# A change to a kernel

A Trainium2 kernel in Tile. Each change is traced through the code before it is run; then its result is given, and at the end why.

## The kernel

This version passes the check below. Parts that the changes do not touch are left out, as marked.

~~~python
from contextlib import ExitStack
import concourse.bass as bass
import concourse.tile as tile
from concourse import mybir
from concourse.masks import make_identity
from concourse._compat import with_exitstack
F32 = mybir.dt.float32
BF = mybir.dt.bfloat16
I32 = mybir.dt.int32
AF = mybir.ActivationFunctionType
ALU = mybir.AluOpType
AX = mybir.AxisListType
PSUM = bass.MemoryType.PSUM
DRAM = bass.MemoryType.DRAM
EPS = 1e-5
def split_edges(n_edges):
    for p in range(128, 0, -1):
        if n_edges % p == 0:
            return p, n_edges // p
@with_exitstack
def general_path(
    ctx: ExitStack,
# ... lines 23 to 34 left out
):
    nc = tc.nc
    P = 128
    N, D = x.shape
    E, A = edge_attr.shape
    L, R = weights.shape[:2]
    NT = (N + P - 1) // P
    NP = NT * P
    K = R * NP
    HI = K // P
    NLAST = N - (NT - 1) * P
    EP, ET = split_edges(E)
    S = P - 1
    T = 4 * ((E // S + 1 + 3) // 4)
    ROWS = T * S + 1
    A1 = A + 1
    W = A + 3
    PAD = float(K + 1)
    DC = D // P
    NB = (R + 1) * DC
    const = ctx.enter_context(tc.tile_pool(name="const", bufs=1))
    dram = ctx.enter_context(tc.tile_pool(name="dram", bufs=1, space=DRAM))
    table = dram.tile([ROWS, W], F32, name="table")
    attr_t = dram.tile([A1, T * P], F32, name="attr_t")
    sums = dram.tile([K, D], F32, name="sums")
    x_mid = [dram.tile([N, D], F32, name=f"x_mid{l}") for l in range(L - 1)]
    def unordered(ins, group, reason):
        tc.declare_no_dep(ins.ins, group=group, reason=reason)
        tc.add_to_no_dep_group(group, ins.ins)
    def after_all(ins, earlier):
        for e in earlier:
            tc.add_manual_dep(ins.ins, e.ins.name, mybir.DependencyInfo(
                mybir.DependencyClass.Sync, mybir.DependencyReason.DATA))
    ident = const.tile([P, P], F32, name="ident")
    make_identity(nc, ident)
    ident_b = const.tile([P, P], BF, name="ident_b")
    nc.vector.tensor_copy(ident_b, ident)
    iota_f = const.tile([P, P], F32, name="iota_f")
    nc.gpsimd.iota(iota_f, pattern=[[1, P]], base=0, channel_multiplier=0,
                   allow_small_or_imprecise_dtypes=True)
    rel = const.tile([P, P], F32, name="rel")
    nc.gpsimd.iota(rel, pattern=[[1, P]], base=0, channel_multiplier=-1,
                   allow_small_or_imprecise_dtypes=True)
    row_f = const.tile([P, 1], F32, name="row_f")
    nc.gpsimd.iota(row_f, pattern=[[1, 1]], base=0, channel_multiplier=1,
                   allow_small_or_imprecise_dtypes=True)
    before = const.tile([P, P], F32, name="before")
    nc.vector.tensor_scalar(before, rel, 0.0, None, op0=ALU.is_gt)
    after = const.tile([P, P], F32, name="after")
    nc.vector.tensor_scalar(after, rel, 0.0, None, op0=ALU.is_lt)
    shift = const.tile([P, P], F32, name="shift")
    nc.vector.tensor_scalar(shift, rel, 1.0, None, op0=ALU.is_equal)
    ones = const.tile([P, P], F32, name="ones")
    nc.vector.memset(ones, 1.0)
    b_sb = const.tile([1, L, D], F32, name="b_sb")
    nc.scalar.dma_start(b_sb, biases[None, :, :])
    ew_sb = const.tile([A1, D], F32, name="ew_sb")
    nc.scalar.dma_start(ew_sb[:A, :], edge_w)
    nc.scalar.dma_start(ew_sb[A:A1, :], edge_b[None, :])
    x0 = const.tile([P, NT, D], F32, name="x0")
# ... lines 95 to 99 left out
    inv = const.tile([P, HI], F32, name="inv")
    src_i = const.tile([P, T], I32, name="src_i")
    seg = const.tile([P, T], F32, name="seg")
    row_i = const.tile([P, T], I32, name="row_i")
    GA = 8
    with tc.tile_pool(name="keys", bufs=1) as keys, tc.tile_pool(name="hot", bufs=3) as hot, \
            tc.tile_pool(name="hist", bufs=1, space=PSUM) as hist_p:
        zero = keys.tile([P, 2048], F32, name="zero")
# ... lines 108 to 114 left out
        pad = keys.tile([P, W], F32, name="pad")
# ... lines 116 to 121 left out
        dst_i = keys.tile([EP, ET], I32, name="dst_i")
        nc.sync.dma_start(dst_i, dst.rearrange("(p t) -> p t", p=EP))
        typ_i = keys.tile([EP, ET], I32, name="typ_i")
        nc.sync.dma_start(typ_i, edge_type.rearrange("(p t) -> p t", p=EP))
        src_e = keys.tile([EP, ET], I32, name="src_e")
        nc.sync.dma_start(src_e, src.rearrange("(p t) -> p t", p=EP))
        lo_i = keys.tile([EP, ET], I32, name="lo_i")
        nc.vector.tensor_scalar(lo_i, dst_i, P - 1, None, op0=ALU.bitwise_and)
        hi_i = keys.tile([EP, ET], I32, name="hi_i")
        nc.vector.tensor_scalar(hi_i, dst_i, 7, None, op0=ALU.arith_shift_right)
        lo = keys.tile([EP, ET], BF, name="lo")
        nc.vector.tensor_copy(lo, lo_i)
        hi = keys.tile([EP, ET], BF, name="hi")
        nc.vector.scalar_tensor_tensor(hi, typ_i, float(NT), hi_i, op0=ALU.mult, op1=ALU.add)
        meta = keys.tile([EP, ET, 3], F32, name="meta")
        nc.vector.memset(meta[:, :, 0], 1.0)
        key = keys.tile([EP, ET], F32, name="key")
        nc.vector.scalar_tensor_tensor(key, typ_i, float(NP), dst_i, op0=ALU.mult, op1=ALU.add)
        nc.vector.tensor_scalar(meta[:, :, 1], key, 1.0, None, op0=ALU.add)
        nc.vector.tensor_copy(meta[:, :, 2], src_e)
        iota_b = keys.tile([P, HI if HI > P else P], BF, name="iota_b")
        nc.gpsimd.iota(iota_b, pattern=[[1, iota_b.shape[1]]], base=0, channel_multiplier=0,
                       allow_small_or_imprecise_dtypes=True)
        before_b = keys.tile([P, P], BF, name="before_b")
        nc.vector.tensor_copy(before_b, before)
        def one_hots(t0, g):
            oh_lo = hot.tile([EP, GA, P], BF, name="oh_lo")
            nc.vector.tensor_tensor(oh_lo[:, :g], iota_b[:EP, None, :P].to_broadcast([EP, g, P]),
                                    lo[:, t0:t0 + g, None].to_broadcast([EP, g, P]), op=ALU.is_equal)
            oh_hi = hot.tile([EP, GA, HI], BF, name="oh_hi")
            nc.vector.tensor_tensor(oh_hi[:, :g], iota_b[:EP, None, :HI].to_broadcast([EP, g, HI]),
                                    hi[:, t0:t0 + g, None].to_broadcast([EP, g, HI]), op=ALU.is_equal)
            return oh_lo, oh_hi
        count_p = hist_p.tile([P, HI], F32, name="count_p")
# ... lines 156 to 161 left out
        count = keys.tile([P, HI], F32, name="count")
        nc.vector.tensor_copy(count, count_p)
        least1 = keys.tile([P, HI], F32, name="least1")
        nc.vector.tensor_scalar(least1, count, 1.0, None, op0=ALU.max)
        nc.vector.reciprocal(inv, least1)
        run_a = keys.tile([P, HI], F32, name="run_a")
        run_b = keys.tile([P, HI], F32, name="run_b")
# ... lines 169 to 175 left out
        first_p = hist_p.tile([P, HI], F32, name="first_p")
        nc.tensor.matmul(first_p, before, count, start=True, stop=False)
        nc.tensor.matmul(first_p, ones, cur, start=False, stop=True)
        first = keys.tile([P, HI], F32, name="first")
        nc.vector.tensor_copy(first, first_p)
        used_p = hist_p.tile([P, HI], F32, name="used_p")
        nc.tensor.matmul(used_p, ident, first, start=True, stop=False, skip_group_check=True)
        place = keys.tile([EP, ET], F32, name="place")
        puts = []
        place_i = keys.tile([EP, ET], I32, name="place_i")
        with tc.tile_pool(name="rank", bufs=3) as rank, \
                tc.tile_pool(name="rank_p", bufs=2, space=PSUM) as rank_p:
            for t0 in range(0, ET, GA):
                g = min(GA, ET - t0)
                rec = rank.tile([EP, GA, W], F32, name="rec", bufs=4)
# ... lines 191 to 194 left out
                for h0 in range(0, g, 4):
                    h = min(4, g - h0)
                    row_p = rank_p.tile([P, 4, P], F32, name="row_p")
# ... lines 198 to 201 left out
                    lo_t = rank.tile([P, 4, P], F32, name="lo_t")
                    nc.vector.tensor_scalar(lo_t[:, :h, :EP], row_p[:, :h, :EP], row_f, None,
                                            op0=ALU.is_equal)
                    same = rank.tile([EP, 4, P], BF, name="same")
# ... lines 206 to 210 left out
                    for i0 in range(0, h, 2):
                        n = min(2, h - i0)
                        at_p = rank_p.tile([EP, 2, HI], F32, name="at_p")
                        for i in range(i0, i0 + n):
                            used = rank.tile([P, HI], F32, name="used", bufs=4)
# ... lines 216 to 223 left out
                        mine = rank.tile([EP, 2, HI], F32, name="mine")
# ... lines 225 to 235 left out
    with tc.tile_pool(name="prep1", bufs=1) as prep1, tc.tile_pool(name="prep", bufs=3) as prep, \
            tc.tile_pool(name="prep_p", bufs=2, space=PSUM) as prep_p:
        key1 = prep1.tile([P, T], F32, name="key1")
        for t0 in range(0, T, GA):
            g = min(GA, T - t0)
            rec = prep.tile([P, GA, W], F32, name="rec_s")
# ... lines 242 to 246 left out
            turned = prep.tile([A1, GA, P], F32, name="turned")
            for h0 in range(0, g, 4):
                h = min(4, g - h0)
                turn_p = prep_p.tile([A1, 4, P], F32, name="turn_p")
# ... lines 251 to 255 left out
        begins = prep1.tile([P, T, 2], F32, name="begins")
        for c0 in range(0, T, 512):
            c1 = min(T, c0 + 512)
            prev_p = prep_p.tile([P, 512], F32, name="prev_p")
# ... lines 260 to 262 left out
            seg_p = prep_p.tile([P, 512], F32, name="prev_p")
# ... lines 264 to 266 left out
        nowhere = prep1.tile([P, 1], F32, name="nowhere")
        nc.vector.tensor_scalar(nowhere, row_f, PAD, None, op0=ALU.add)
        minus = prep1.tile([P, 1], F32, name="minus")
        nc.vector.tensor_scalar(minus, nowhere, 1.0, -1.0, op0=ALU.add, op1=ALU.mult)
        done = prep1.tile([P, 1], F32, name="done")
        nc.vector.tensor_scalar(done, row_f, 0.0, None, op0=ALU.is_gt)
        for c0 in range(0, T, 200):
            c1 = min(T, c0 + 200)
            to_p = prep_p.tile([P, 200, 2], F32, name="to_p")
            for t0 in range(c0, c1, 4):
                h = min(4, c1 - t0)
                oh = prep.tile([P, 4, P], F32, name="oh_seg")
# ... lines 279 to 283 left out
            to = prep.tile([P, 200, 2], F32, name="to")
            nc.vector.tensor_copy(to[:, :c1 - c0], to_p[:, :c1 - c0])
            row_s = prep.tile([P, 200], F32, name="row_s")
# ... lines 287 to 290 left out
    state = ctx.enter_context(tc.tile_pool(name="state", bufs=1))
    x_sb = state.tile([P, NT, D], F32, name="x_sb")
    edge = ctx.enter_context(tc.tile_pool(name="edge", bufs=3))
    wpool = ctx.enter_context(tc.tile_pool(name="wpool", bufs=1))
    node = ctx.enter_context(tc.tile_pool(name="node", bufs=1))
    eps = const.tile([P, 1], F32, name="eps")
    nc.vector.memset(eps, EPS)
    def edge_phase(l, x_rows, readers):
        with tc.tile_pool(name=f"edge_p{l}", bufs=3, space=PSUM) as edge_p:
            last, puts = None, []
            for t0 in range(0, T, 2):
                if t0 % GA == 0:
                    g = min(GA, T - t0)
                    at = edge.tile([A1, GA, P], F32, name="at", bufs=2)
                    nc.sync.dma_start(at[:, :g, :].rearrange("a g p -> a (g p)"),
                                      attr_t[:, t0 * P:(t0 + g) * P])
                xs = edge.tile([P, 2, D], F32, name="xs", bufs=2)
                ew_p = edge_p.tile([P, 2, D], F32, name="ew_p")
# ... lines 309 to 314 left out
                oh = edge.tile([P, 2, P], F32, name="oh")
                nc.vector.tensor_tensor(oh, iota_f[:, None, :].to_broadcast([P, 2, P]),
                                        seg[:, t0:t0 + 2, None].to_broadcast([P, 2, P]), op=ALU.is_equal)
                prod = edge.tile([P, 2, D], F32, name="prod", bufs=2)
                nc.vector.tensor_mul(prod, ew_p, xs)
                msg = edge.tile([P, 2, D], F32, name="msg", bufs=2)
                nc.scalar.activation(msg, prod, AF.Relu)
                sum_p = edge_p.tile([P, 2, D], F32, name="sum_p")
# ... lines 323 to 329 left out
                res = edge.tile([P, 2, D], F32, name="res", bufs=2)
# ... lines 331 to 340 left out
    def load_weights(l):
        w_sb = wpool.tile([P, NB, D], F32, name="w_sb")
        nc.scalar.dma_start(w_sb[:, :R * DC, :], weights[l].rearrange("r (c p) e -> p (r c) e", p=P))
        nc.scalar.dma_start(w_sb[:, R * DC:, :], roots[l].rearrange("(c p) e -> p c e", p=P))
        return w_sb
    def node_phase(l, w_sb, x_in, x_out, puts):
        loads = []
        rows = sums.rearrange("(r c p) d -> c p r d", r=R, p=P)
        with tc.tile_pool(name=f"node_p{l}", bufs=2, space=PSUM) as node_p:
            for c in range(NT):
                n = P if c < NT - 1 else NLAST
                h = node.tile([P, R, D], F32, name="h", bufs=2)
                loads.append(nc.sync.dma_start(h, rows[c]))
                after_all(loads[-1], puts)
                hs = node.tile([P, R, D], F32, name="hs")
                nc.vector.tensor_mul(hs, h, inv[:, c::NT, None].to_broadcast([P, R, D]))
                t_p = node_p.tile([P, NB, P], F32, name="t_p")
                for k in range(NB):
                    r, d = divmod(k, DC)
                    block = hs[:, r, d * P:(d + 1) * P] if r < R else x_in[:, c, d * P:(d + 1) * P]
                    nc.tensor.transpose(t_p[:, k, :], block, ident)
                t_s = node.tile([P, NB, P], F32, name="t_s")
                nc.scalar.activation(t_s[:, :NB // 2], t_p[:, :NB // 2], AF.Copy)
                nc.vector.tensor_copy(t_s[:, NB // 2:], t_p[:, NB // 2:])
                o_p = node_p.tile([P, D], F32, name="o_p")
                for k in range(NB):
                    nc.tensor.matmul(o_p, t_s[:, k, :], w_sb[:, k, :], start=(k == 0), stop=False)
                nc.tensor.matmul(o_p, ones[0:1, :], b_sb[:, l, :], start=False, stop=True)
                nc.vector.scalar_tensor_tensor(x_sb[:, c, :], o_p, 0.0, x_in[:, c, :],
                                               op0=ALU.max, op1=ALU.add)
                if x_out is not None:
                    nc.scalar.dma_start(x_out[c * P:c * P + n, :], x_sb[:n, c, :])
                    continue
                y = node.tile([P, D], F32, name="y")
                nc.vector.tensor_add(y, x_sb[:, c, :], x0[:, c, :])
                stats = node.tile([P, nc.vector.BN_STATS_DIM], F32, name="stats")
                nc.vector.bn_stats(stats, y)
                mv = node.tile([P, nc.vector.BN_AGGR_DIM], F32, name="mv")
                nc.vector.bn_aggr(mv, stats)
                std = node.tile([P, 1], F32, name="std")
                nc.scalar.activation(std, mv[:, 1:2], AF.Sqrt, bias=eps)
                rstd = node.tile([P, 1], F32, name="rstd")
                nc.vector.reciprocal(rstd, std)
                o_s = node.tile([P, D], F32, name="o_s", bufs=2)
                nc.vector.tensor_scalar(o_s, y, mv[:, 0:1], rstd, op0=ALU.subtract, op1=ALU.mult)
                nc.sync.dma_start(out[c * P:c * P + n, :], o_s[:n, :])
        return loads
# ... lines 388 to 393 left out
def ordered_path(ctx, tc, x, attr_laid, A, weights, roots, biases, edge_w, edge_b, out, src, src_i, seg, place_i, consts, x_root,
                 first_rows, node_i):
    nc = tc.nc
    P = 128
    N, D = x.shape
    E = src.shape[0]
    L, R = weights.shape[:2]
    NT = (N + P - 1) // P
    T = (E + P - 1) // P
    T -= T % -2
    U = T // 2
    assert OCT * A == P
    DC = D // P
    WK = R * WIN
    AHEAD = 9
# ... lines 409 to 415 left out
            reach.append((lo % RING, hi % RING))
        else:
            reach.append((0, RING - 1))
    ident, ones, iota_w, ew_sb, seed = consts
    dram = ctx.enter_context(tc.tile_pool(name="dram_o", bufs=1, space=DRAM))
    x_mid = [dram.tile([N + P, D], F32, name=f"x_mid{l}") for l in range(L - 1)]
    big = ctx.enter_context(tc.tile_pool(name="big", bufs=1))
    src_r = big.tile(list(src_i.shape), I32, name="src_r")
    src_e = big.tile([P, 2 * FIRST], I32, name="src_e")
    came = big.tile([P, 2 * FIRST, P], F32, name="came")
    came_i = came.bitcast(I32)
    full_ones = big.tile([P, P], BF, name="full_ones")
    nc.vector.memset(full_ones, 1.0)
    bias = big.tile([PARTS, 2, D], BF, name="bias")
    scratch = came.rearrange("p t e -> p (t e)")
    left, rows_of = scratch[:, :D], scratch[:, D:2 * D]
    row, is_row = scratch[:, 2 * D:2 * D + 1], scratch[:, 2 * D + 1:2 * D + 1 + PARTS]
    part = big.tile([P, D], BF, name="part")
    nc.vector.tensor_copy(row, node_i)
    nc.vector.memset(rows_of, 0.0)
    for k in range(PARTS):
        rest = seed[:, 0, :] if k == 0 else left
        nc.vector.tensor_scalar(is_row[:, k:k + 1], row, float(k), None, op0=ALU.is_equal)
        nc.vector.tensor_copy(part, rest)
        nc.vector.tensor_sub(left, rest, part)
        nc.vector.scalar_tensor_tensor(rows_of, part, is_row[:, k:k + 1], rows_of, op0=ALU.mult, op1=ALU.add)
    for i in range(2):
        nc.vector.tensor_copy(bias[:, i, :], rows_of[:PARTS, :])
    x_all = big.tile([P, NT, D], F32, name="x_all")
    acc = big.tile([P, DC + 1, R, ASIDE + 2 * P + WIN], F32, name="acc")
    inv = big.tile([P, NT, R], F32, name="inv")
    zero = big.tile([P, 1], F32, name="zero_o")
    nc.vector.memset(zero, 0.0)
    eps = big.tile([P, 1], F32, name="eps")
    nc.vector.memset(eps, EPS)
    for c in range(DC + 1):
        if c < DC // 2:
            nc.vector.memset(acc[:, c], 0.0)
        else:
            nc.scalar.activation(acc[:, c].rearrange("p r n -> p (r n)"),
                                 zero.to_broadcast([P, R * (ASIDE + 2 * P + WIN)]), AF.Copy)
    nc.vector.memset(x_all[:, NT - 1, :], 0.0)
    for rows_of in x_mid:
        nc.scalar.dma_start(rows_of[N - P:N, :], x_all[:, NT - 1, :])
    edge = ctx.enter_context(tc.tile_pool(name="edge", bufs=2))
    rows = ctx.enter_context(tc.tile_pool(name="rows", bufs=ROWS))
    wpool = ctx.enter_context(tc.tile_pool(name="wpool", bufs=1))
    o_pool = ctx.enter_context(tc.tile_pool(name="o_p", bufs=1, space=PSUM))
    r_pool = ctx.enter_context(tc.tile_pool(name="r_p", bufs=1, space=PSUM))
    at_groups = list(dict.fromkeys(u // GROUP for u in order))
    def first_of(p, n):
        return p == 0 or order[p - 1] // n != order[p] // n
    def last_of(p, n):
        return p == U - 1 or order[p + 1] // n != order[p] // n
    def opens(u):
        p = order.index(u)
        return p == 0 or span_of[order[p - 1]] != span_of[u]
    def closes(u):
        p = order.index(u)
        return p == U - 1 or span_of[order[p + 1]] != span_of[u]
    def load_x(c0):
        n = min(6, NT - 1 - c0)
        if n > 0:
            nc.scalar.dma_start(x_all[:, c0:c0 + n, :], x[c0 * P:(c0 + n) * P, :].rearrange("(c p) d -> p c d", p=P))
        if c0 + 6 >= NT - 1:
            last = N - (NT - 1) * P
            nc.scalar.dma_start(x_all[:last, NT - 1, :], x[N - last:, :])
    def load_root(l):
        r_sb = wpool.tile([P, DC, D], F32, name="r_sb")
        nc.sync.dma_start(r_sb, roots[l].rearrange("(c p) e -> p c e", p=P))
        b_sb = wpool.tile([P, D], F32, name="b_sb")
        nc.sync.dma_start(b_sb, biases[l:l + 1, :].to_broadcast([P, D]))
        return r_sb, b_sb
    def load_at(g):
        at = edge.tile([P, GROUP // 2, P], F32, name="at", bufs=3)
        nc.sync.dma_start(at.rearrange("p q e -> p (q e)"), attr_laid[g])
        return at
    def find_rows():
        mine = src_i[:, 2 * order[0]:2 * (order[0] + FIRST)]
        for to, of, there in ((src_r, src_i, N + P), (src_e, mine, N)):
            nc.vector.tensor_scalar(to, of, float(P), float(there), op0=ALU.is_lt, op1=ALU.mult)
            nc.vector.scalar_tensor_tensor(to, of, float(-P), to, op0=ALU.add, op1=ALU.add)
    def find_came():
        e = 2 * P * order[0]
        nc.scalar.dma_start(came_i.rearrange("p t e -> p (t e)"),
                            src[e:e + 2 * FIRST * P][None, :].to_broadcast([P, 2 * FIRST * P]))
        for t in range(2 * FIRST):
            nc.vector.tensor_scalar(came[:, t, :], came_i[:, t, :], node_i[:, 0:1], None, op0=ALU.is_equal)
    def layer(l, r_sb, b_sb, ats, early, pools):
        h_pool = pools.enter_context(tc.tile_pool(name="h_p", bufs=2, space=PSUM))
        ew_pool = pools.enter_context(tc.tile_pool(name="ew_p", bufs=OCT // 2, space=PSUM))
# ... lines 507 to 510 left out
        take_at, turn_at, add_at = by_step(taken), by_step(turns), by_step(added)
        x_rows = x if l == 0 else x_mid[l - 1]
        w_sb = wpool.tile([P, R * DC, D], F32, name="w_sb")
        CH = DC + 1 if l == 0 else DC
        xs, ew_ps, ohs, h_ps, h_ss, o_ps, rs = {}, {}, {}, {}, {}, {}, {}
        x0s, mvs, oh_bs, t_ss, places = {}, {}, {}, {}, []
        r_next, ats_next, early_next = (None, None), {}, {}
        seen, h_bank = [0], {}
        def gather(u):
            p = order.index(u)
            if p < FIRST:
                xs[u // 2] = early[u // 2]
            else:
                if first_of(p, 2):
                    xs[u // 2] = room(rows, D)
                gather_pair(nc, xs[u // 2], x_rows, src_i if l == 0 else src_r, u)
        def pairs_of(q):
            return range(min(2, U - 2 * q))
        def seed_ew(q):
            n = len(pairs_of(q))
            ew_ps[q] = ew_pool.tile([P, 2, 2, D], F32, name="ew_p")
            if len(ew_ps) > OCT // 2:
                nc.scalar.activation(ew_ps[q][:, :n], seed[:, None, :, :].to_broadcast([P, n, 2, D]), AF.Copy)
        def make_ew(q):
            n = len(pairs_of(q))
            at = ats[2 * q // GROUP][:, q % (GROUP // 2), :]
            done = seen[0]
            seen[0] += n
            for k in range(max(0, min(n, OCT - done))):
                nc.tensor.matmul(ew_ps[q][:, k].rearrange("p i d -> p (i d)"), full_ones[:PARTS, :],
                                 bias.rearrange("p i d -> p (i d)"), start=True, stop=False)
            for k in range(n):
                half = slice(k * 2 * A, (k + 1) * 2 * A)
                nc.tensor.matmul(ew_ps[q][:, k].rearrange("p i d -> p (i d)"), at[half, :],
                                 ew_sb[half].rearrange("p i d -> p (i d)"), start=False, stop=True,
                                 skip_group_check=done + k >= OCT)
        def gather_early(p):
            u = order[p]
            if first_of(p, 2):
                early_next[u // 2] = room(rows, D)
            gather_pair(nc, early_next[u // 2], x_mid[l][:N, :], src_e, u, order[0])
        def complete(q):
            for k in pairs_of(q):
                rest = (r_pool if k else o_pool).tile([P, 2, D], F32, name="r_p" if k else "o_p")
                for i in range(2):
                    nc.tensor.matmul(rest[:, i, :], came[:, 4 * q + 2 * k + i - 2 * order[0], :], x_all[:, 0, :],
                                     start=True, stop=True)
                nc.vector.tensor_add(xs[q][:, k], rest, xs[q][:, k])
        def weigh(q, pairs=None):
            pairs = pairs_of(q) if pairs is None else pairs
            there = xs[q][:, pairs.start:pairs.stop]
            nc.vector.tensor_mul(there, ew_ps[q][:, pairs.start:pairs.stop], there)
            nc.scalar.activation(there, there, AF.Relu)
        def weigh_last(q, k):
            for i in range(2):
                there = xs[q][:, k, i, :]
                nc.vector.tensor_mul(there, ew_ps[q][:, k, i, :], there)
                nc.scalar.activation(there, there, AF.Relu)
        def one_hot(q):
            ohs[q] = edge.tile([P, 4, WK], F32, name="oh", bufs=3)
            n = 2 * len(pairs_of(q))
            for t in reversed(range(n)):
                nc.vector.tensor_scalar(ohs[q][:, t, :], iota_w, seg[:, 4 * q + t:4 * q + t + 1], None,
                                        op0=ALU.is_equal)
            if l == 0:
                oh_bs[q] = edge.tile([P, 4, WK], BF, name="oh_b", bufs=3)
                nc.scalar.activation(oh_bs[q][:, :n], ohs[q][:, :n], AF.Copy)
        def reduce(u):
            span = span_of[u]
            bank, part = banks[span]
            first = opens(u) and part == 0
            if first:
                h_bank[bank] = h_pool.tile([P, 4 * P], F32, name="h_p")
            if opens(u):
                h_ps[span] = h_bank[bank][:, part * D:] if share > 1 else h_bank[bank]
            h_p = h_ps[span]
            if turned(span):
                for i in range(2):
                    t = u % 2 * 2 + i
                    nc.tensor.matmul(h_p[:WK, :D], ohs[u // 2][:, t, :], xs[u // 2][:, u % 2, i, :],
                                     start=(i == 0 and first), stop=(i == 1 and closes(u)), skip_group_check=True)
                    if l == 0:
                        nc.tensor.matmul(h_p[:WK, D:D + 1], oh_bs[u // 2][:, t, :], full_ones[:, 0:1],
                                         start=False, stop=(i == 1 and closes(u)), skip_group_check=True)
                return
            for i in range(2):
                for d in range(CH):
                    nc.tensor.matmul(h_p[:, d * WK:(d + 1) * WK],
                                     xs[u // 2][:, u % 2, i, d * P:(d + 1) * P] if d < DC else full_ones,
                                     (ohs if d < DC else oh_bs)[u // 2][:, u % 2 * 2 + i, :],
                                     start=(i == 0 and d == 0 and first), stop=(i == 1 and closes(u)), skip_group_check=True)
        def take(span):
            n = D + 1 if l == 0 else D
            h_ss[span] = edge.tile([P, D + 1], F32, name="h_s", bufs=4)
            nc.scalar.activation(h_ss[span][:WK, :n], h_ps[span][:WK, :n], AF.Copy)
        def turn(span):
            for d in range(DC):
                nc.tensor.transpose(h_ps[span][:, d * WK:(d + 1) * WK], h_ss[span][:WK, d * P:(d + 1) * P], ident[:WK, :WK])
            if l == 0:
                nc.tensor.matmul(h_ps[span][:, DC * WK:(DC + 1) * WK], h_ss[span][:WK, D:D + 1].to_broadcast([WK, P]),
                                 ident[:WK, :WK], start=True, stop=True)
        def add(span):
            u = span[0]
            if places[:1] != [u // 8]:
                u0 = u // 8 * 8
                _, loaded = nc.values_load_multi_w_load_instructions(
                    place_i[0:1, u0:min(u0 + 8, U)], engines=[mybir.EngineType.DVE], min_val=0,
                    max_val=ASIDE + 2 * P - 1, skip_runtime_bounds_check_because="it is a place in acc")
                places[:] = [u // 8, *loaded]
            place = nc.s_assert_within(places[1 + u % 8], *reach[u],
                                       skip_runtime_bounds_check_because="it is a place in acc")
            there = acc[:, :CH, :, bass.ds(place, WIN)]
            nc.vector.tensor_tensor(there, h_ps[span][:, :CH * WK].rearrange("p (c r w) -> p c r w", c=CH, r=R), there, op=ALU.add)
        def root_turn(c):
            rs[c] = r_pool.tile([P, 2, DC * P], F32, name="r_p")
            for d in range(DC):
                nc.tensor.transpose(rs[c][:, 0, d * P:(d + 1) * P], x_all[:, c, d * P:(d + 1) * P], ident)
        def root_turned(c):
            t_ss[c] = edge.tile([P, DC, P], F32, name="t_s", bufs=1)
            nc.scalar.activation(t_ss[c], rs[c][:, 0, :], AF.Copy)
        def root_mul(c):
            for d in range(DC):
                nc.tensor.matmul(rs[c][:, 1, :], t_ss[c][:, d, :], r_sb[:, d, :], start=(d == 0), stop=(d == DC - 1))
        def root_keep(c):
            nc.vector.tensor_add(x_root[:, at_root[c], :], rs[c][:, 1, :], b_sb)
            if l == L - 1:
                nc.vector.tensor_add(x_all[:, c, :], x_all[:, c, :], x0s[c])
        def parts_of(c):
            return ((0,), (1, 2)) if c else ((0,), (1,), (2,))
        def node_mul(c, part):
            n = min(P, N - c * P)
            slot = slot_of(c)
            o_p = o_ps[c, part] = (r_pool if part == 1 and c < 2 else o_pool).tile(
                [P, 2, D], F32, name="r_p" if part == 1 and c < 2 else "o_p")
            for j, r in enumerate(parts_of(c)[part]):
                for d in range(DC):
                    nc.tensor.matmul(o_p[:n, j, :], acc[:, d, r, slot:slot + n], w_sb[:, r * DC + d, :],
                                     start=(d == 0), stop=(d == DC - 1))
            if l == 0 and part == 0:
                for r in range(R):
                    nc.tensor.transpose(o_p[:n, 1, r:r + 1], acc[0:1, DC, r, slot:slot + n], ident[0:1, 0:1])
        def slot_of(c):
            return c % (RING // P) * P if c > 1 else ASIDE + c * P
        def move():
            there = acc[:, :CH, :, ASIDE + P:ASIDE + 2 * P]
            nc.vector.tensor_add(there, there, acc[:, :CH, :, P:2 * P])
        def wrap():
            nc.vector.tensor_add(acc[:, :CH, :, :WIN], acc[:, :CH, :, :WIN], acc[:, :CH, :, RING:ASIDE])
        def clear(slot):
            nc.scalar.activation(acc[:, :CH, :, slot:slot + P],
                                 zero[:, :, None, None].to_broadcast([P, CH, R, P]), AF.Copy)
            if slot == 0:
                nc.scalar.activation(acc[:, :CH, :, RING:ASIDE], zero[:, :, None, None].to_broadcast([P, CH, R, WIN]),
                                     AF.Copy)
        def node_end(c, part):
# ... lines 666 to 680 left out
            stats = edge.tile([P, nc.vector.BN_STATS_DIM], F32, name="stats")
            nc.vector.bn_stats(stats[:n], x_all[:n, c, :])
            mv = mvs[c] = edge.tile([P, nc.vector.BN_AGGR_DIM + 1], F32, name="mv")
            nc.vector.bn_aggr(mv[:n, :nc.vector.BN_AGGR_DIM], stats[:n])
        def deviate(c):
            n = min(P, N - c * P)
            nc.scalar.activation(mvs[c][:n, 2:3], mvs[c][:n, 1:2], AF.Sqrt, bias=eps[:n])
        def norm(c):
            n = min(P, N - c * P)
            mv = mvs[c]
            nc.vector.reciprocal(mv[:n, 1:2], mv[:n, 2:3])
            nc.vector.tensor_scalar(x_all[:n, c, :], x_all[:n, c, :], mv[:n, 0:1], mv[:n, 1:2],
                                    op0=ALU.subtract, op1=ALU.mult)
            nc.sync.dma_start(out[c * P:c * P + n, :], x_all[:n, c, :])
        def load_x0(c):
            n = min(P, N - c * P)
            x0s[c] = edge.tile([P, D], F32, name="x0", bufs=2)
            if n < P:
                nc.vector.memset(x0s[c], 0.0)
            nc.sync.dma_start(x0s[c][:n, :], x[c * P:c * P + n, :])
# ... lines 701 to 710 left out
        for it in range(-11, max(starts) + 8):
            def pair(k):
                return order[it + k] if 0 <= it + k < U else None
# ... lines 714 to 740 left out
            if pair(3) is not None and first_of(it + 3, 2):
                if l > 0 and it + 3 < FIRST:
                    complete(pair(3) // 2)
                if pair(3) // 2 != order[-1] // 2:
# ... lines 745 to 788 left out
            for span in add_at.get(it, ()):
                add(span)
        return (*r_next, ats_next, early_next)
    with tc.manual_schedule():
        state = (*load_root(0), {}, first_rows)
        for l in range(L):
            with ExitStack() as pools:
                state = layer(l, *state, pools)
WIN = 40
RING = 1024
ASIDE = RING + WIN
ROOTS = 24
GROUP = 8
ROWS = 8
OCT = 4
PARTS = 3
FIRST = 6
ASTRAY = 1024
def spans_of(N, E):
    P = 128
    U = -(-E // (2 * P))
    K = first_pairs(N, E)
    node = lambda e: N * min(1.0, e / E) ** 2
    spans, u = [], 0
    while u < U:
        v = u + 1
        while v < U and v != K:
            wide = node(2 * P * (v + 1)) - node(2 * P * u)
            if wide + 2 + 3 * wide / (2 * P * (v + 1 - u)) ** 0.5 > WIN:
                break
            v += 1
# ... lines 820 to 822 left out
def turned(span):
    return span[0] > 0 and span[1] > span[0] + 1
def first_pairs(N, E):
    P = 128
    U = -(-E // (2 * P))
    done = min(U, -(-int(E * min(1.0, (P / N) ** 0.5)) // (2 * P)) + 4)
    return -(-done // GROUP) * GROUP
def order_of(N, E):
    U = -(-E // 256)
    K = first_pairs(N, E)
    return list(range(K, U)) + list(range(K - 1, -1, -1))
def stages(N, E, share):
    order = order_of(N, E)
    at = {u: p for p, u in enumerate(order)}
    spans = sorted(spans_of(N, E), key=lambda s: min(at[s[0]], at[s[1] - 1]))
    opens = [min(at[u], at[v - 1]) for u, v in spans]
    closes = [max(at[u], at[v - 1]) for u, v in spans]
    taken, turns, added, banks = {}, {}, {}, {}
    groups, n = [], 0
# ... lines 842 to 847 left out
    for k, group in enumerate(groups):
# ... lines 849 to 851 left out
        by = min(opens[groups[k + 2][0]] - 1, done + (4 if some else 3)) if late else 0
        by = max(by, done + 1 + some)
        for j, n in enumerate(group):
            s = spans[n]
            banks[s] = k, j
            added[s] = by
            if turned(s):
                turns[s] = max(done + 1, by - 1)
                taken[s] = max(done + 1, turns[s] - 1)
            elif late and j < len(group) - 1:
                added[s] = max(done + 1, by - 1)
    return taken, turns, added, banks
def schedule(N, E, share):
    P = 128
    U = -(-E // (2 * P))
    NT = -(-N // P)
    K = first_pairs(N, E)
    spans = spans_of(N, E)
    order = order_of(N, E)
    added = {s: p + 1 for s, p in stages(N, E, share)[2].items()}
    done = []
    for c in range(NT):
        edges = E * min(1.0, (P * (c + 1) / N) ** 0.5)
        u = U if c == NT - 1 else min(U, -(-int(edges) // (2 * P)) + 4)
        done.append(max(added[s] for s in spans if s[0] >= K and (s[0] < u or s[0] == K)))
    node = lambda e: int(N * min(1.0, max(0.0, e / E)) ** 2)
    least = [node(2 * P * u - ASTRAY) for u in range(U)]
    most = [node(2 * P * u + ASTRAY) for u in range(U)]
    moved = done[1] + 1
    starts = [0] * NT
    step = moved
    for c in range(2, NT):
        step = starts[c] = max(done[c] + 2, step + 4)
    starts[1] = max([step + 4] + [added[s] for s in spans if s[0] < K and any(most[u] + WIN > P for u in range(*s))])
    starts[0] = max(max(added.values()), starts[1] + 4)
    for u, v in spans:
        p = added[u, v]
        if u >= K:
            assert all(p <= starts[c] or least[u] >= P * (c + 1) for c in range(2, NT))
            assert p <= moved or least[u] >= 2 * P
            assert all(p < starts[c] or least[u] >= P * c for c in range(8, NT, 8))
            for b in range(RING // P + 1, (most[u] + WIN - 1) // P + 1):
                assert (moved + 2 if b - RING // P == 1 else starts[b - RING // P] + 4) < p
        else:
            assert most[u] <= 2 * P and (p <= starts[1] or most[u] + WIN <= P)
    return order, starts, moved, least, most
def room(rows, D):
    return rows.tile([128, 2, 2, D], F32, name="xs", bufs=ROWS)
def gather_pair(nc, xs, x_rows, src_i, u, u0=0):
    for i in range(2):
        t = 2 * (u - u0) + i
        nc.gpsimd.indirect_dma_start(
            out=xs[:, u % 2, i, :], out_offset=None, in_=x_rows[:, :],
            in_offset=bass.IndirectOffsetOnAxis(ap=src_i[:, t:t + 1], axis=0))
@with_exitstack
def kernel_body(ctx, tc, x, src, dst, edge_attr, edge_type, weights, roots, biases, edge_w,
                            edge_b, attr_laid, src_laid, dst_laid, type_laid, out):
    nc = tc.nc
    P = 128
    N, D = x.shape
    E = src.shape[0]
    NT = (N + P - 1) // P
    TC = src_laid.shape[1]
    T = (E + P - 1) // P
    T -= T % -2
    U = T // 2
    WK = 3 * WIN
    K = schedule(N, E, 1)[0][0]
    keep = ctx.enter_context(tc.tile_pool(name="keep", bufs=1))
    ident = keep.tile([P, P], F32, name="ident_o")
    make_identity(nc, ident)
    ones = keep.tile([1, P], F32, name="ones_o")
    nc.vector.memset(ones, 1.0)
    iota_w = keep.tile([P, WK], F32, name="iota_w")
    nc.gpsimd.iota(iota_w, pattern=[[1, WK]], base=0, channel_multiplier=0,
                   allow_small_or_imprecise_dtypes=True)
    node_i = keep.tile([P, 1], F32, name="node_i")
    nc.gpsimd.iota(node_i, pattern=[[0, 1]], base=0, channel_multiplier=1, allow_small_or_imprecise_dtypes=True)
    src_i = keep.tile([P, TC], I32, name="src_io")
    seg = keep.tile([P, TC], F32, name="seg_o")
    src_f = keep.tile([P, 2 * FIRST], I32, name="src_f")
    place_i = keep.tile([1, U], I32, name="place_i")
    flag = keep.tile([1, 1], I32, name="flag")
    ew_sb = keep.tile([P, 2, D], F32, name="ew_sb")
    seed = keep.tile([P, 2, D], F32, name="seed")
    A = edge_attr.shape[1]
    x_root = keep.tile([P, ROOTS, D], F32, name="x_root")
    with tc.tile_pool(name="look", bufs=1) as look, tc.tile_pool(name="look_p", bufs=2, space=PSUM) as look_p, \
            tc.manual_schedule():
        nc.sync.dma_start(src_f, src_laid[:, 2 * K:2 * (K + FIRST)])
        nc.sync.dma_start(src_i, src_laid)
        dst_raw = look.tile([P, TC], I32, name="dst_raw")
        nc.scalar.dma_start(dst_raw, dst_laid)
        typ_raw = look.tile([P, TC], I32, name="typ_raw")
        nc.sync.dma_start(typ_raw, type_laid)
        nc.vector.memset(ew_sb, 0.0)
        for i in range(2):
            nc.scalar.dma_start(seed[:, i, :], edge_b[None, :].to_broadcast([P, D]))
        for j in range(OCT):
            nc.scalar.dma_start(ew_sb[j * A:(j + 1) * A, j % 2, :], edge_w)
        limits = look.tile([1, 2, U], F32, name="limits")
        nc.gpsimd.iota(limits, pattern=[[2 * ASTRAY, 2], [2 * P, U]], base=-ASTRAY, channel_multiplier=0,
                       allow_small_or_imprecise_dtypes=True)
        ends = look.tile([P, 4], F32, name="ends")
        nc.vector.memset(ends, 0.0)
        base_i = look.tile([1, U + 1], I32, name="base_i")
        nc.vector.memset(base_i, 0)
        nc.vector.tensor_scalar(limits, limits, 0.0, float(E), op0=ALU.max, op1=ALU.min)
        nc.vector.scalar_tensor_tensor(limits, limits, N / E ** 2, limits, op0=ALU.mult, op1=ALU.mult)
        first_rows = {}
        for u in schedule(N, E, 1)[0][:FIRST]:
            if u // 2 not in first_rows:
                j = 4 * len(first_rows)
                first_rows[u // 2] = x_root[:, j:j + 4, :].rearrange("p (k i) d -> p k i d", k=2)
            gather_pair(nc, first_rows[u // 2], x, src_f, u, K)
        dst_t = look.tile([P, TC], F32, name="dst_t")
        nc.vector.tensor_copy(dst_t, dst_raw)
        base = look.tile([1, U], F32, name="base")
        nc.vector.tensor_scalar(base, dst_t[0:1, 0:2 * U:2], float(N - 1), 0.0, op0=ALU.min, op1=ALU.max)
        base_g = look.tile([1, U], F32, name="base_g")
        nc.vector.tensor_copy(base_g, base)
        for u, v in spans_of(N, E):
            if v > u + 1:
                nc.vector.tensor_copy(base_g[:, u + 1:v], base[:, u:u + 1].to_broadcast([1, v - u - 1]))
        base_p = look_p.tile([P, 512], F32, name="base_p", bufs=1)
        nc.tensor.matmul(base_p[:, :U], ones, base_g, start=True, stop=True)
        nc.vector.tensor_sub(limits[:, 0, :], limits[:, 0, :], base)
        nc.vector.scalar_tensor_tensor(limits[:, 1, :], base, 0.01, limits[:, 1, :], op0=ALU.add, op1=ALU.subtract)
        astray = look.tile([1, 1], F32, name="astray")
        nc.vector.tensor_reduce(astray, limits, AX.XY, ALU.max)
        off = look.tile([P, TC], F32, name="off")
        nc.vector.tensor_tensor(off[:, :2 * U].rearrange("p (u i) -> p u i", i=2),
                                dst_t[:, :2 * U].rearrange("p (u i) -> p u i", i=2),
                                base_p[:, :U, None].to_broadcast([P, U, 2]), op=ALU.subtract)
        tiles, last = divmod(E, P)
        nc.vector.tensor_reduce(ends[:, 0:1], off[:, :tiles], AX.X, ALU.max)
        nc.vector.tensor_reduce(ends[:, 2:3], off[:, :tiles], AX.X, ALU.min)
        if last:
# ... lines 990 to 992 left out
        beyond = look.tile([P, 1], F32, name="beyond")
        nc.vector.tensor_tensor(beyond, ends[:, 0:1], ends[:, 1:2], op=ALU.max)
        nc.vector.tensor_scalar(beyond, beyond, float(1 - WIN), None, op0=ALU.add)
        nc.vector.scalar_tensor_tensor(beyond, ends[:, 2:3], -1.0, beyond, op0=ALU.mult, op1=ALU.max)
        beyond_p = look_p.tile([1, P], F32, name="beyond_p", bufs=1)
        nc.tensor.transpose(beyond_p, beyond, ident)
        worst = look.tile([1, 1], F32, name="worst")
        nc.vector.tensor_reduce(worst, beyond_p, AX.X, ALU.max)
        nc.vector.tensor_tensor(worst, worst, astray, op=ALU.max)
        nc.vector.tensor_scalar(flag, worst, 0.0, None, op0=ALU.is_gt)
        typ_t = look.tile([P, TC], F32, name="typ_t")
        nc.vector.tensor_copy(typ_t, typ_raw)
        nc.vector.tensor_copy(base_i[:, :U], base_g)
        ring_i = look.tile([1, U + 1], I32, name="ring_i")
        nc.vector.tensor_scalar(ring_i, base_i, RING - 1, None, op0=ALU.bitwise_and)
        ring = look.tile([1, U + 1], F32, name="ring")
        nc.vector.tensor_copy(ring, ring_i)
        nc.vector.tensor_scalar(ring[:, :K], base_g[:, :K], float(ASIDE), None, op0=ALU.add)
        nc.vector.tensor_copy(place_i, ring[:, :U])
        nc.vector.scalar_tensor_tensor(seg[:, :2 * U], typ_t[:, :2 * U], float(WIN), off[:, :2 * U],
                                       op0=ALU.mult, op1=ALU.add)
    unordered = nc.values_load(flag[0:1, 0:1], min_val=0, max_val=1)
    with tc.If(unordered == 0):
        ordered_path(tc, x, attr_laid, edge_attr.shape[1], weights, roots, biases, edge_w, edge_b, out, src, src_i, seg, place_i,
                     (ident, ones, iota_w, ew_sb, seed), x_root, first_rows, node_i)
    with tc.If(unordered > 0):
        general_path(tc, x, src, dst, edge_attr, edge_type, weights, roots, biases, edge_w, edge_b, out)
_INS = ['x', 'src', 'dst', 'edge_attr_32', 'edge_type_3', 'L0_gnn_weights', 'L0_gnn_roots',
        'L0_gnn_biases', 'L0_gnn_edge_w', 'L0_gnn_edge_b']
def laid_out(inputs):
    import numpy as _np
    P = 128
    attr = _np.asarray(inputs["edge_attr_32"])
    E, A = attr.shape
    U = -(-E // (2 * P))
    G = -(-U // GROUP)
    rows = _np.zeros((G * GROUP * 2 * P, A), attr.dtype)
    rows[:E] = attr
    laid = rows.reshape(G, GROUP // 2, 2, 2, P, A).transpose(0, 2, 3, 5, 1, 4)
    out = {"attr_laid": _np.ascontiguousarray(laid).reshape(G, OCT * A, GROUP // 2 * P)}
    for name, pad in (("src", 0), ("dst", 0), ("edge_type_3", 1000)):
        a = _np.full(U * 2 * P, pad, _np.asarray(inputs[name]).dtype)
# ... lines 1035 to 1037 left out
def kernel(**inputs):
    import numpy as _np
    import concourse.bacc as _bacc
    import concourse.tile as _tile
    from concourse import mybir as _mybir
    from concourse.bass_utils import run_bass_kernel_spmd as _run
    nc = _bacc.Bacc("TRN2", target_bir_lowering=False, num_devices=1, dynamic_dma_scratch_size=4096)
    arrays, args = {}, []
    for name in _INS:
        a = _np.ascontiguousarray(inputs[name])
        arrays[f"in_{name}_dram"] = a
        args.append(nc.dram_tensor(f"in_{name}_dram", a.shape, _mybir.dt.from_np(a.dtype),
                                   kind="ExternalInput").ap())
    for name, a in laid_out(inputs).items():
        arrays[f"in_{name}_dram"] = a
        args.append(nc.dram_tensor(f"in_{name}_dram", a.shape, _mybir.dt.from_np(a.dtype),
                                   kind="ExternalInput").ap())
    shape = tuple(inputs["x"].shape)
    args.append(nc.dram_tensor("out_0_dram", shape, _mybir.dt.float32, kind="ExternalOutput").ap())
    with _tile.TileContext(nc) as tc:
        kernel_body(tc, *args)
    r = _run(nc, [arrays], core_ids=[0])
    return r.results[0]["out_0_dram"]
~~~

## The check

Each version is built for the chip and then run in the instruction-level simulator with its race detector on. The run must end, and the outputs must be finite and agree with the reference within bounds. A version can fail by a data race, a semaphore race, a deadlock, NaN or inf, wrong values, a read of memory that it has not written, or a refusal by the build. The simulator fills memory that was never written with NaN and refuses most reads of bytes that still belong to an earlier tile. Tile gives a tile its slot at its first write; tiles of one tag take their slots in the order in which the code first writes them, while other ready work may be reordered; a deadlock over slots is found when the kernel is built.

## Change 1, to the kernel above

~~~diff
--- before.py
+++ after.py
@@ -523,7 +523,7 @@
             else:
                 if first_of(p, 2):
                     xs[u // 2] = room(rows, D)
-                gather_pair(nc, xs[u // 2], x_rows, src_i if l == 0 else src_r, u)
+                gather_pair(nc, xs[u // 2], x_rows, src_i if l == 0 else src_r, u, edges=E - 2 * P * u)
         def pairs_of(q):
             return range(min(2, U - 2 * q))
         def seed_ew(q):
@@ -897,12 +897,13 @@
     return order, starts, moved, least, most
 def room(rows, D):
     return rows.tile([128, 2, 2, D], F32, name="xs", bufs=ROWS)
-def gather_pair(nc, xs, x_rows, src_i, u, u0=0):
+def gather_pair(nc, xs, x_rows, src_i, u, u0=0, edges=256):
     for i in range(2):
+        n = min(128, max(2, edges - 128 * i))
         t = 2 * (u - u0) + i
         nc.gpsimd.indirect_dma_start(
-            out=xs[:, u % 2, i, :], out_offset=None, in_=x_rows[:, :],
-            in_offset=bass.IndirectOffsetOnAxis(ap=src_i[:, t:t + 1], axis=0))
+            out=xs[:n, u % 2, i, :], out_offset=None, in_=x_rows[:, :],
+            in_offset=bass.IndirectOffsetOnAxis(ap=src_i[:n, t:t + 1], axis=0))
 @with_exitstack
 def kernel_body(ctx, tc, x, src, dst, edge_attr, edge_type, weights, roots, biases, edge_w,
                             edge_b, attr_laid, src_laid, dst_laid, type_laid, out):
~~~

### Trace

1. The hunks, in order.
- Hunk 1, `gather`: the call to `gather_pair` gains `edges=E - 2 * P * u`. It touches the `xs` tiles of pool `rows` (tag `xs`, `bufs=ROWS` = 8) in every layer.
- Hunk 2, `gather_pair`: new argument `edges=256`, new `n = min(128, max(2, edges - 128 * i))`. The destination becomes `xs[:n, u % 2, i, :]` and the offsets `src_i[:n, t:t + 1]`. No pool, PSUM bank or tag changes size.

2. The other two callers. `gather_pair(nc, first_rows[u // 2], x, src_f, u, K)` and `gather_pair(nc, early_next[u // 2], x_mid[l][:N, :], src_e, u, order[0])` take the default 256. That gives n = min(128, 256) = 128 for i = 0 and min(128, 128) = 128 for i = 1, so both still write 128 partitions.

3. Values of n in `gather`. `T = (E + P - 1) // P`, then `T -= T % -2` rounds T up to even, so U = ceil(E/256).
- u = K + 6 (the first pair with p ≥ `FIRST`) and a middle u: edges ≥ 257 whenever u < U − 1, so n = 128 twice.
- u = U − 1: edges = r = E − 256(U − 1), with 1 ≤ r ≤ 256.
- r = 256: n = 128, 128. Nothing changes.
- r = 200: n = 128, 72. r = 128: n = 128, 2. r = 100: n = 100, 2.

Any E that is not a multiple of 256 leaves partitions n..127 of `xs[q][:, u % 2, 1, :]` unwritten by the gather, with q = (U − 1) // 2.

4. Does pair U − 1 reach the new call? `order` is `list(range(K, U)) + list(range(K - 1, -1, -1))`, so its position is p = U − 1 − K. `if p < FIRST` diverts only positions 0 to 5. The constants `RING = 1024` and `ROOTS = 24` suit a graph of many node tiles, so U − K > 6 is expected. E is not printed. `laid_out` pads to `U * 2 * P` with type 1000, `kernel_body` has `tiles, last = divmod(E, P)`, and the floor of 2 in the diff serves an empty last tile. All of this points to r < 256 without proving it.

5. Who else writes partitions n..127 of that tile? `room` only returns `rows.tile([128, 2, 2, D], ...)`, with no memset. `complete` writes `xs[q][:, k]` only under `l > 0 and it + 3 < FIRST`, and it also reads `xs` as an input. Before the change, the pad index 0 in `src_laid` made the gather fill these rows with a real row. No printed line fills them now. Lines 714 to 740 and 745 to 788 are left out.

6. The first reader. `weigh` takes `there = xs[q][:, pairs.start:pairs.stop]` and runs `nc.vector.tensor_mul(there, ew_ps[q][:, pairs.start:pairs.stop], there)` over all 128 partitions. `weigh_last` reads `xs[q][:, k, i, :]`, also full height, but is tied to `order[-1] // 2`, which is quad 0. Neither was narrowed to `:n`. The multiply therefore reads partitions n..127 before this tile has written them.

7. What do those bytes hold? The tag has 8 slots. In layer 0, positions 0 to 5 use `first_rows` in `x_root`, so `room` tiles start at p = 6, one per two pairs. The tile for U − 1 is about number (U − 1 − K − 6)/2 + 1.
- Above 8, meaning U − K above about 22, the slot is reused and the bytes belong to an earlier `xs` tile. The simulator refuses that read.
- At 8 or below, the bytes may be fresh and hold NaN in layer 0.

`first_pairs` puts K near E·sqrt(128/N)/256 + 4, a minority of U, so reuse is the likely case.

8. Would the zero one-hot hide it? For padded edges `seg` = 1000·40 + `off`, outside `iota_w`'s 0..119, so the `oh` rows are zero. That cancels finite stale values in `reduce`, but the refused read in `weigh` comes earlier. In the fresh case the fault is already at the read in `tensor_mul`, zero weights or not.

9. Legality and order of the narrowed DMA. It stays on `nc.gpsimd`, starts at partition 0, and has matching counts n on destination and offsets. The Trainium skill, "DMA: Bandwidth & Descriptors", says all 16 engines post the increment on the software path whatever the shape, so the completion count is the same. The Trainium skill does not state a minimum row count for an indirect gather; the floor keeps n ≥ 2. Tile still orders the tile's first write after the slot's release and `weigh` after the gathers. No instruction or wait is added or removed.

10. Forecast. With E not a multiple of 256, `tensor_mul` in `weigh` for quad (U − 1) // 2 of layer 0 reads unwritten partitions on every schedule. In a reused slot this is a refused read of an earlier tile's bytes, which ranks first. A fresh slot ranks second. A pass needs r = 256, the general path taken, or a fill in the unprinted lines. The run is expected to stop at that read.

Verdict before the run: it reads memory that it has not written, or goes out of bounds (chance of passing: 10 in 100).

### Result

The version read memory that it had not written, or went out of bounds.

~~~text
RuntimeError: Attempt to read data for sbuf tensor xs_8824 (id: 670) accessed memory that's potentially conflicting with
  - xs_8373 (line 899, id: 644)
~~~

## Trying a fix

Steps 5 to 7 found it: xs_8824 (id 670), allocated in room (line 899), is read at full height while rows from n up still belong to the earlier xs_8373 (id 644). A repair can write those rows; zeroing in gather_pair covers every reader, including weigh and reduce.

~~~diff
--- before.py
+++ after.py
@@ -902,4 +902,6 @@
         n = min(128, max(2, edges - 128 * i))
         t = 2 * (u - u0) + i
+        if n < 128:
+            nc.gpsimd.memset(xs[:, u % 2, i, :], 0.0)
         nc.gpsimd.indirect_dma_start(
             out=xs[:n, u % 2, i, :], out_offset=None, in_=x_rows[:, :],
~~~

The fill starts at partition 0 and covers the whole slice, and Tile makes the short gather wait for it. The padded rows then give relu(0), and their zero one-hot rows add nothing. No tile grows. The new risk is one more Pool instruction under manual_schedule, which may wait for the slot's release; the gather already waited there, in the same queue, so a deadlock is unlikely. Chance of passing: 90 in 100.

The patched version passed the check.

The run confirms that zeroing the slice first cures the refused read without deadlock or race; the patched version was not run on a chip. The narrowed gather stays, but must now wait for a fill of all 128 partitions. The forecast's "one more Pool instruction" is too few: each layer's last pair adds one fill, or two when r is below 128. Narrowing `weigh` and the `reduce` matmuls is the other place.

## Why change 1 failed

The deciding rule is the check's, and the message applies it: for most reads, every byte read must have been written under the current tile. Before the change the full-height gather, over indices that `laid_out` pads with 0, met it for the same multiply.

By the code, only the checker objects to the reused-slot read. The stale bytes are an earlier tile's finite values, and pad type 1000 puts `seg` at 40000 plus `off`, outside `iota_w`'s 0..119 for any N well below 40000. The one-hot rows are zero there and add nothing in `reduce` (not run on a chip).

The trace in hindsight. Step 10's list of ways to pass leaves out U − K = 6, where the last pair would take the full-height early gather.

Steps 3 and 6 decided it: a narrowed writer against a full-height reader. Step 7 chose the reused slot over a fresh one.

The result settles four doubts: E is not a multiple of 256, U − K exceeds 6, the ordered path ran, and no left-out line fills those partitions. It shows a reused slot but names neither layer nor reader, so "layer 0" in step 10 stays likely only.

Steps 4 and 7 guessed at the unprinted E. Step 5 and the tie of `weigh_last` to quad 0 in step 6 rested on left-out lines. The second case named, a fresh slot, is also closed in the patched version, whose fill writes all 128 partitions before each short gather.

To carry over. When a gather into a rotating tile is narrowed to `:n` partitions for the tail, list every reader of that tile and check that each is narrowed too or that the remaining partitions are written under the new tile. A zero mask applied later does not excuse the earlier read.
